# A change to a kernel

A Trainium2 kernel in raw Bass. Each change is traced through the code before it is run; then its result is given, and at the end why.

## The inputs

From the reference program:

~~~python
kernel_name = 'mk_conv_preact_d2_conv_nchw384_r4_29048f'
_drawn_inputs = setup_inputs
def setup_inputs(seed: int=0):
    np.random.seed(seed)
    _w = jnp.asarray
    def _rec_inputs():
        import jax
        import jax.numpy as jnp
        _gk = jax.random.key(seed)
        x = -0.0002221 + 1 * jax.random.normal(jax.random.fold_in(_gk, 1), (4, 96, 32, 32), jnp.float32)
        return x
    x = _rec_inputs()
    def _L0_conv_setup():
        import jax, jax.numpy as jnp
        import numpy as np
        NUM_HEADS = 8
        EPS = 1e-12
        def _l2norm(t):
            n = jnp.sqrt(jnp.sum(t * t, axis=-1, keepdims=True))
            return t / jnp.maximum(n, EPS)
        key = jax.random.key(seed)
        ks = jax.random.split(key, 4)
        c = 96
        x = jax.random.normal(ks[0], (4, c, 32, 32), dtype=jnp.float32)
        qkv_w = jax.random.normal(ks[1], (3 * c, c), dtype=jnp.float32) * (1.0 / np.sqrt(c))
        proj_w = jax.random.normal(ks[2], (c, c), dtype=jnp.float32) * (1.0 / np.sqrt(c))
        proj_b = jax.random.normal(ks[3], (c,), dtype=jnp.float32) * 0.01
        temperature = jnp.ones((NUM_HEADS, 1, 1), dtype=jnp.float32)
        return {'x': x, 'qkv_w': qkv_w, 'proj_w': proj_w, 'proj_b': proj_b, 'temperature': temperature}
    _L0_conv_all = _L0_conv_setup()
    _L0_conv_in = {k: v for k, v in _L0_conv_all.items() if k in ('qkv_w', 'proj_w', 'proj_b', 'temperature')}
    del _L0_conv_all
    def _L1_conv_setup():
        import jax, jax.numpy as jnp
        import numpy as np
        B, DIM, H, W = (2, 96, 64, 64)
        HID = DIM * 1
        P = 8
        key = jax.random.key(seed)
        k0, k1, k2, k3, k4 = jax.random.split(key, 5)
        x = jax.random.normal(k0, (B, DIM, H, W), jnp.float32)
        fft_filter = jax.random.normal(k1, (HID, P, P // 2 + 1), jnp.float32)
        w_in = jax.random.normal(k2, (HID, DIM), jnp.float32) * (1.0 / np.sqrt(DIM))
        w_dw = jax.random.normal(k3, (HID, 1, 3, 3), jnp.float32) * (1.0 / 3.0)
        w_out = jax.random.normal(k4, (DIM, HID // 2), jnp.float32) * (1.0 / np.sqrt(HID // 2))
        return {'x': x, 'fft_filter': fft_filter, 'w_in': w_in, 'w_dw': w_dw, 'w_out': w_out}
    _L1_conv_all = _L1_conv_setup()
    _L1_conv_in = {k: v for k, v in _L1_conv_all.items() if k in ('fft_filter', 'w_in', 'w_dw', 'w_out')}
    del _L1_conv_all
    return {'x': x, 'L0_conv_qkv_w': _L0_conv_in['qkv_w'], 'L0_conv_proj_w': _L0_conv_in['proj_w'], 'L0_conv_proj_b': _L0_conv_in['proj_b'], 'L0_conv_temperature': _L0_conv_in['temperature'], 'L1_conv_fft_filter': _L1_conv_in['fft_filter'], 'L1_conv_w_in': _L1_conv_in['w_in'], 'L1_conv_w_dw': _L1_conv_in['w_dw'], 'L1_conv_w_out': _L1_conv_in['w_out']}
def setup_inputs(seed=0):
    import zlib
    import numpy as np
    out = dict(_drawn_inputs(seed))
    spreads = {'L0_conv_temperature': (1.0, 0.6)}
    factors = {'L0_conv_proj_b': 6.22}
    for name, (base, spread) in spreads.items():
        noise = np.random.default_rng([zlib.crc32(name.encode()), seed]).standard_normal(out[name].shape)
        drawn = base * np.exp(spread * noise) if base else spread * noise
        out[name] = jnp.asarray(drawn.astype(out[name].dtype))
    for name, factor in factors.items():
        out[name] = (out[name] * factor).astype(out[name].dtype)
    return out
~~~

## The kernel

This version passes the check below. Lines that stand in the diff are not repeated here, as marked.

~~~python
import math
from contextlib import ExitStack
import numpy as np
import concourse.bass as bass
from concourse import mybir
ALU = mybir.AluOpType
ACT = mybir.ActivationFunctionType
AX = mybir.AxisListType
F32 = mybir.dt.float32
B, C, H, W = 4, 96, 32, 32
PIX = H * W
HEADS = 8
HD = C // HEADS
GROUP = C // 32
EPS = 1e-5
L2_EPS = 1e-12
P = 8
FREQ = P * P
HALF = PIX // 2
STRIP = 128
STRIPS = HALF // STRIP
GATED = C // 2
# ... lines 23 to 29 stand in the diff
def frequencies():
    own = [(0, 0), (0, 4), (4, 0), (4, 4)]
    pairs = [(ky, kx) for kx in (1, 2, 3) for ky in range(P)] + [(ky, kx) for kx in (0, 4) for ky in (1, 2, 3)]
    return own, pairs
def basis():
    own, pairs = frequencies()
    y, x = np.meshgrid(np.arange(P), np.arange(P), indexing="ij")
    waves, back = [], []
    for ky, kx in own:
        waves.append(np.cos(2 * math.pi * (ky * y + kx * x) / P))
        back.append(1 / FREQ)
    for ky, kx in pairs:
        for wave in (np.cos, np.sin):
            waves.append(wave(2 * math.pi * (ky * y + kx * x) / P))
            back.append(2 / FREQ)
    return np.stack([w.ravel() for w in waves], 1), np.array(back)
def both_patches(block):
    out = np.zeros((2 * FREQ, 2 * FREQ), np.float32)
    out[:FREQ, :FREQ] = block
    out[FREQ:, FREQ:] = block
    return out
def filter_selection():
    own, pairs = frequencies()
    keys = own + [k for k in pairs for _ in range(2)]
    out = np.zeros((P * (P // 2 + 1), 2 * FREQ), np.float32)
    for f, (ky, kx) in enumerate(keys):
        for row in {ky, (-ky) % P} if kx in (0, 4) else {ky}:
            share = 0.5 if kx in (0, 4) and ky not in (0, 4) else 1.0
            out[row * (P // 2 + 1) + kx, f] = out[row * (P // 2 + 1) + kx, FREQ + f] = share
    return out
K_IDENT, K_GROUP, K_MASK, K_DFT, K_BACK, K_SEL = 0, 112, 208, 304, 432, 560
K_EARLY = 208
K_ALL = 688
def constants():
    waves, back = basis()
    out = np.zeros((128, K_ALL), np.float32)
    out[:LANES, K_IDENT:K_IDENT + LANES] = np.eye(LANES)
    out[:C, K_GROUP:K_GROUP + C] = np.kron(np.eye(C // GROUP), np.full((GROUP, GROUP), 1 / GROUP))
    out[:C, K_MASK:K_MASK + C] = MASKED * (1 - np.kron(np.eye(HEADS), np.ones((HD, HD))))
    out[:, K_DFT:K_DFT + 128] = both_patches(waves)
    out[:, K_BACK:K_BACK + 128] = both_patches((waves * back).T)
    out[:P * (P // 2 + 1), K_SEL:K_SEL + 128] = filter_selection()
    return out
def unit_spectrum():
# ... lines 74 to 113 stand in the diff
    with ExitStack() as ctx:
        def sb(name, shape):
            return ctx.enter_context(nc.sbuf_tensor(name, shape, F32))
        def sem(name):
            return ctx.enter_context(nc.semaphore(name))
        X = sb("X", [C, B, PIX])
        XN = sb("XN", [C, B, PIX])
        XNT = sb("XNT", [STRIP, B, 2 * STRIPS, C])
        XF = sb("XF", [C + 1, B, PIX])
        Z = sb("Z", [STRIP, B, 2 * STRIPS, LANES])
        PAD = sb("PAD", [LANES, B, H + 2, PW])
        ACC = sb("ACC", [LANES, B, PIX])
        GE = sb("GE", [GATED, B, PIX])
        GT = sb("GT", [GATED, B, PIX])
        CST = sb("CST", [128, K_ALL])
        WQK = sb("WQK", [C, 2 * C])
        WV = sb("WV", [C, C])
        PRJ = sb("PRJ", [C, C])
        WIN = sb("WIN", [C, C])
        WOUT = sb("WOUT", [GATED, C])
        FLT = sb("FLT", [P * (P // 2 + 1), C])
        FREAL = sb("FREAL", [2 * FREQ, C])
        DW = sb("DW", [LANES, TAPS])
        DIAG = sb("DIAG", [LANES, max(PE_TAPS), LANES])
        PB = sb("PB", [C, 1])
        TEMP = sb("TEMP", [C, 1])
        ONES = sb("ONES", [C, 1])
        MEANW = sb("MEANW", [C, 1])
        POWER = sb("POWER", [C, 2])
# ... lines 143 to 149 stand in the diff
        G = sb("G", [C, B, C])
        TK = sb("TK", [C, B, C])
        QQ = sb("QQ", [C, B, 2 * C])
        NRM = sb("NRM", [C, B, 2])
        RN = sb("RN", [C, B, 2])
        KL = sb("KL", [C, B, C])
        LM = sb("LM", [C, B, C])
        PR = sb("PR", [C, B, C])
        PJ = sb("PJ", [C, B, C])
        Q1 = sb("Q1", [C, B, C])
        A = sb("A", [C, B, C + 1])
# ... lines 161 to 167 stand in the diff
            return ST[:, b, which:which + 1]
        CH = [ctx.enter_context(nc.psum_tensor(f"CH{i}", [128, 512], F32)) for i in range(2)]
        AB = [ctx.enter_context(nc.psum_tensor(f"AB{i}", [128, 512], F32)) for i in range(2)]
        VB = [ctx.enter_context(nc.psum_tensor(f"VB{i}", [128, 512], F32)) for i in range(2)]
        CV = ctx.enter_context(nc.psum_tensor("CV", [128, 2, 512], F32))
        x_in = [sem(f"x_in{b}") for b in range(B)]
        early_in, weights_in, late_in = sem("early_in"), sem("weights_in"), sem("late_in")
# ... lines 175 to 181 stand in the diff
        qk_sum, qk_set, logit_sum = sem("qk_sum"), sem("qk_set"), sem("logit_sum")
        norm_set, rnorm_set, logit_set = sem("norm_set"), sem("rnorm_set"), sem("logit_set")
        kl_set, turned_sum = sem("kl_set"), sem("turned_sum")
        rq_set = sem("rq_set")
        exp_set, attn_set = sem("exp_set"), sem("attn_set")
# ... lines 187 to 192 stand in the diff
        conv_sum, tap_set = sem("conv_sum"), sem("tap_set")
        gelu_set, gate_set = sem("gelu_set"), sem("gate_set")
        stored = sem("stored")
        block = ctx.enter_context(nc.Block())
        @block.sync
        def _(sp):
            sp.dma_start(X[:, 0, :], x[0]).then_inc(x_in[0], 16)
# ... lines 200 to 206 stand in the diff
                    sp.dma_start(out[b][:, HALF * h:HALF * (h + 1)],
                                 X[:, b, HALF * h:HALF * (h + 1)]).then_inc(stored, 16)
            sp.wait_ge(stored, 16 * 2 * B)
        @block.gpsimd
        def _(pool):
            nc.gpsimd.memset(POWER[:], -0.5).then_inc(pool_set, 1)
            nc.gpsimd.memset(ONES[:], 1.0).then_inc(pool_set, 1)
            nc.gpsimd.memset(MEANW[:], 1.0 / PIX).then_inc(pool_set, 1)
            nc.gpsimd.memset(Z[:, :, :, GATED:GELU_AT].rearrange("p b s z -> p (b s) z"),
                             0.0).then_inc(pool_set, 1)
            nc.gpsimd.memset(PAD[:, :, 0::H + 1, :], 0.0).then_inc(pool_set, 1)
# ... lines 218 to 224 stand in the diff
                    nc.gpsimd.tensor_tensor(col(b, RSTD), col(b, VAR), POWER[:, 0:1], ALU.pow).then_inc(rstd_set, 1)
                elif step[0] == "logits":
                    pool.wait_ge(norm_set, b + 1)
                    nc.gpsimd.tensor_tensor(RN[:, b, :], NRM[:, b, :], POWER[:], ALU.pow).then_inc(rnorm_set, 1)
                elif step[0] == "group":
                    pool.wait_ge(var2_set, b + 1)
                    nc.gpsimd.tensor_tensor(col(b, R2), col(b, V2E), POWER[:, 0:1], ALU.pow).then_inc(rstd2_set, 1)
        @block.scalar
        def _(act):
            act.dma_start(WQK[:], wqkT).then_inc(weights_in, 16)
            act.dma_start(WV[:], wv).then_inc(weights_in, 16)
            act.dma_start(PRJ[:], projT).then_inc(weights_in, 16)
            act.dma_start(PB[:], proj_b).then_inc(weights_in, 16)
            act.dma_start(TEMP[:], temp).then_inc(weights_in, 16)
            act.dma_start(WIN[:], w_inT).then_inc(weights_in, 16)
            act.dma_start(CST[:, K_EARLY:K_ALL], consts[:, K_EARLY:K_ALL]).then_inc(late_in, 16)
            act.dma_start(FLT[:], filt).then_inc(late_in, 16)
            act.dma_start(DW[:], w_dw).then_inc(late_in, 16)
            act.dma_start(WOUT[:], w_outT).then_inc(late_in, 16)
            act.dma_start(XF[C:C + 1, :, :].rearrange("p b n -> p (b n)"), unit).then_inc(late_in, 16)
# ... lines 245 to 251 stand in the diff
                    bank = AB[n % 2]
                    n += 1
                    act.wait_ge(a_full, n)
                    bias, func = 0.0, ACT.Copy
                    if step[0] == "turn":
                        dst = XNT[:, b, STRIPS * h:STRIPS * (h + 1), :]
                        src = bank[:, 0:STRIPS * C].rearrange("p (s c) -> p s c", c=C)
                    elif step[0] == "spec":
                        dst, src = XF[0:C, b, HALF * h:HALF * (h + 1)], bank[0:C, :]
                    elif step[0] == "back":
                        if b == 0 and h == 0:
                            act.wait_ge(pool_set, 6)
                        dst = PAD[:, b, 1 + ROWS * h:1 + ROWS * (h + 1), 1:1 + W]
                        src = bank[0:LANES, :].rearrange("c (y x) -> c y x", x=W)
                    else:
                        dst, src = X[:, b, HALF * h:HALF * (h + 1)], bank[0:C, :]
                        bias, func = col(b, BIAS), ACT.Identity
                    nc.scalar.activation(dst, src, func, bias=bias).then_inc(a_free, 1)
                elif step[0] == "norm":
                    act.wait_ge(shift_set, b + 1)
                    nc.scalar.activation(XN[:, b, :], X[:, b, :], ACT.Identity, bias=col(b, SHIFT),
                                         scale=col(b, RSTD)).then_inc(xn_set, 1)
                elif step[0] == "softmax":
# ... lines 275 to 283 stand in the diff
            def then(ins):
                done[0] += 1
# ... lines 286 to 309 stand in the diff
                    dve.wait_ge(shift_set, b + 1)
                    v.tensor_scalar(col(b, MEANXN), MV[:, b, 0:1], col(b, RSTD), col(b, SHIFT),
                                    ALU.mult, ALU.add).then_inc(mean_set, 1)
                    v.tensor_tensor(col(b, STD), col(b, VAR), col(b, RSTD), ALU.mult).then_inc(std_set, 1)
                elif name == "setup":
                    dve.wait_ge(filter_sum, 1)
                    v.tensor_copy(FREAL[:], VB[0][:, 0:C]).then_inc(filter_set, 1)
                    dve.wait_ge(late_in, 16 * 5)
                    for t in range(max(PE_TAPS)):
                        v.tensor_scalar(DIAG[:, t, :], CST[0:LANES, K_IDENT:K_IDENT + LANES], DW[:, t:t + 1],
                                        None, ALU.mult).then_inc(diag_set, 1)
                elif name == "gram":
                    dve.wait_ge(gram_sum, b + 1)
                    v.tensor_copy(G[:, b, :], CV[0:C, 0, 0:C]).then_inc(gram_set, 1)
                    if b == 0:
                        dve.wait_ge(weights_in, 16 * 6)
                    v.tensor_tensor(col(b, BIAS), SG[:, b, 0:1], PB[:], ALU.add).then_inc(bias_set, 1)
                elif name == "project":
                    dve.wait_ge(qk_sum, b + 1)
                    v.tensor_copy(TK[:, b, :], ps[0:C, C:2 * C]).then_inc(qk_set, 1)
                    v.tensor_tensor(QQ[:, b, :], WQK[:], ps[0:C, 0:2 * C], ALU.mult).then_inc(qk_set, 1)
                elif name == "logits":
# ... lines 332 to 337 stand in the diff
                    v.tensor_tensor(col(b, RQ), RN[:, b, 0:1], TEMP[:], ALU.mult).then_inc(rq_set, 1)
                elif name == "softmax":
                    dve.wait_ge(turned_sum, b + 1)
                    dve.wait_ge(rq_set, b + 1)
                    then(v.scalar_tensor_tensor(LM[:, b, :], ps[0:C, 288:288 + C], col(b, RQ),
                                                CST[0:C, K_MASK:K_MASK + C], ALU.mult, ALU.add))
                    v.tensor_reduce(col(b, NMAX), LM[:, b, :], AX.X, ALU.max, negate=True).then_inc(logit_set, 1)
                elif name == "attend":
# ... lines 346 to 351 stand in the diff
                    dve.wait_ge(m_sum, b + 1)
                    dve.wait_ge(std_set, b + 1)
                    v.scalar_tensor_tensor(AT[:, b, :], CST[0:C, K_IDENT:K_IDENT + C], col(b, STD),
                                           ps[0:C, 192:192 + C], ALU.mult, ALU.add).then_inc(a_set, 1)
                    v.scalar_tensor_tensor(A[:, b, 0:C], CST[0:C, K_IDENT:K_IDENT + C], col(b, STD),
                                           ps[0:C, 96:96 + C], ALU.mult, ALU.add).then_inc(a_set, 1)
                elif name == "second":
                    dve.wait_ge(ag_sum, b + 1)
                    v.tensor_tensor(AGA[:, b, :], AT[:, b, :], ps[0:C, 288:288 + C], ALU.mult).then_inc(aga_set, 1)
                elif name == "square":
                    dve.wait_ge(square_sum, b + 1)
                    then(v.tensor_scalar(S2[:, b, 0:1], ps[0:C, 384:385], PB[:, 0:1], None, ALU.add))
                    then(v.tensor_tensor(col(b, TT), S2[:, b, 0:1], ps[0:C, 384:385], ALU.add))
                    v.scalar_tensor_tensor(S2[:, b, 1:2], col(b, TT), PB[:, 0:1], ps[0:C, 385:386],
# ... lines 366 to 377 stand in the diff
                    dve.wait_ge(bt_sum, b + 1)
                    v.tensor_copy(BT[:, b, :], ps[0:C + 1, 0:C]).then_inc(bt_set, 1)
                elif name == "filter":
                    h, n = step[2], through(V_STEPS, step)
                    dve.wait_ge(v_full, n)
                    if b == 0 and h == 0:
                        dve.wait_ge(filter_set, 1)
                    zs = Z[:, b, STRIPS * h:STRIPS * (h + 1), :]
                    for first, at in ((0, 0), (GATED, GELU_AT)):
                        ins = v.tensor_tensor(
                            zs[:, :, at:at + GATED],
                            VB[(n - 1) % 2][:, 0:STRIPS * C].rearrange("p (s c) -> p s c", c=C)[
                                :, :, first:first + GATED],
                            FREAL[:, first:first + GATED].unsqueeze(1).broadcast_to([2 * FREQ, STRIPS, GATED]),
# ... lines 392 to 418 stand in the diff
                    h, n = step[2], through(A_STEPS, step)
                    bank = AB[(n - 1) % 2]
                    if n > 2:
                        pe.wait_ge(a_free, n - 2)
                    if name == "turn":
                        pe.wait_ge(xn_set, b + 1)
                        for s in range(STRIPS):
                            at = HALF * h + STRIP * s
                            ins = nc.tensor.transpose(bank[:, C * s:C * (s + 1)], XN[:, b, at:at + STRIP], ident)
                    elif name == "spec":
                        pe.wait_ge(a_free, through(A_STEPS, ("turn", b, h)))
                        if b == 0 and h == 0:
                            pe.wait_ge(late_in, 16 * 5)
                        for s in range(STRIPS):
                            ins = mm(bank[0:C, STRIP * s:STRIP * (s + 1)], XNT[:, b, STRIPS * h + s, :],
                                     CST[:, K_DFT:K_DFT + 128])
                    elif name == "back":
                        pe.wait_ge(v_free, through(V_STEPS, ("filter", b, h)))
                        if b == 0 and h == 0:
                            pe.wait_ge(pool_set, 4)
                        rows = bank[0:LANES, :].rearrange("c (y s x) -> c s y x", s=STRIPS, x=P)
                        for s in range(STRIPS):
                            ins = mm(rows[:, s], Z[:, b, STRIPS * h + s, :], CST[:, K_BACK:K_BACK + 128])
                    else:
# ... lines 443 to 449 stand in the diff
                    ins.then_inc(a_full, 1)
                elif name == "stats":
                    pe.wait_ge(stats_set, b + 1)
                    if b == 0:
                        pe.wait_ge(early_in, 16)
                    mm(CV[0:C, 1, 2 * b:2 * b + 2], group, MV[:, b, :]).then_inc(group_mean, 1)
                elif name == "gram":
                    pe.wait_ge(a_free, through(A_STEPS, ("turn", b, 1)))
                    if b:
                        pe.wait_ge(gram_set, b)
                    for s in range(2 * STRIPS):
                        ins = mm(CV[0:C, 0, 0:C], XNT[:, b, s, :], XNT[:, b, s, :], start=(s == 0),
                                 stop=(s == 2 * STRIPS - 1))
                    ins.then_inc(gram_sum, 1)
                elif name == "setup":
                    pe.wait_ge(late_in, 16 * 5)
                    mm(VB[0][:, 0:C], CST[0:P * (P // 2 + 1), K_SEL:K_SEL + 128], FLT[:]).then_inc(filter_sum, 1)
                elif name == "project":
                    pe.wait_ge(gram_set, b + 1)
                    if b == 0:
                        pe.wait_ge(weights_in, 16 * 6)
                        pe.wait_ge(pool_set, 3)
                    if b >= 2:
                        pe.wait_ge(bt_set, b - 1)
                    mm(ps[0:C, 0:2 * C], G[:, b, :], WQK[:]).then_inc(qk_sum, 1)
                elif name == "logits":
                    pe.wait_ge(qk_set, 2 * (b + 1))
                    mm(ps[0:C, 384:385], QQ[:, b, 0:C], ONES[:])
                    mm(ps[0:C, 385:386], QQ[:, b, C:2 * C], ONES[:])
                    mm(ps[0:C, 192:192 + C], TK[:, b, :], WQK[:, 0:C]).then_inc(logit_sum, 1)
                elif name == "softmax":
                    pe.wait_ge(kl_set, b + 1)
                    mm(ps[0:C, 288:288 + C], KL[:, b, :], ident).then_inc(turned_sum, 1)
                elif name == "attend":
                    pe.wait_ge(attn_set, b + 1)
                    mm(ps[0:C, 0:C], PR[:, b, :], PJ[:, b, :]).then_inc(q1_sum, 1)
                elif name == "mix":
                    pe.wait_ge(q1_set, b + 1)
                    mm(ps[0:C, 192:192 + C], WV[:], Q1[:, b, :])
                    mm(ps[0:C, 96:96 + C], Q1[:, b, :], WV[:]).then_inc(m_sum, 1)
                elif name == "second":
                    pe.wait_ge(a_set, 2 * (b + 1))
                    pe.wait_ge(mean_set, b + 1)
                    mm(ps[0:C, 384:385], AT[:, b, :], col(b, MEANXN))
                    mm(ps[0:C, 288:288 + C], G[:, b, :], AT[:, b, :]).then_inc(ag_sum, 1)
                elif name == "square":
                    pe.wait_ge(aga_set, b + 1)
                    mm(ps[0:C, 385:386], AGA[:, b, :], MEANW[:]).then_inc(square_sum, 1)
                elif name == "group":
# ... lines 499 to 505 stand in the diff
                    pe.wait_ge(bt_set, b + 1)
                    pe.wait_ge(a_free, through(A_STEPS, ("spec", b, h)))
                    pe.wait_ge(filter_set, 1)
                    if n > 2:
                        pe.wait_ge(v_free, n - 2)
                    for s in range(STRIPS):
                        at = HALF * h + STRIP * s
# ... lines 513 to 531 stand in the diff
    from concourse.bass_utils import run_bass_kernel_spmd
    f32 = np.float32
    qkv = np.asarray(inputs["L0_conv_qkv_w"])
    w_out = np.asarray(inputs["L1_conv_w_out"])
    gates_first = np.r_[GATED:C, 0:GATED]
    dw = np.zeros((LANES, TAPS), f32)
    dw[:GATED] = np.asarray(inputs["L1_conv_w_dw"]).reshape(C, TAPS)[GATED:]
    dw[GELU_AT:] = np.asarray(inputs["L1_conv_w_dw"]).reshape(C, TAPS)[:GATED]
    x = np.asarray(inputs["x"]).reshape(B, C, 2, ROWS, STRIPS, P).transpose(0, 1, 2, 4, 3, 5)
    arrays = {
        "x": x.reshape(B, C, PIX),
        "wqkT": qkv[:2 * C].T,
        "wv": qkv[2 * C:],
        "projT": np.asarray(inputs["L0_conv_proj_w"]).T,
        "proj_b": np.asarray(inputs["L0_conv_proj_b"]).reshape(C, 1),
        "temp": np.repeat(np.asarray(inputs["L0_conv_temperature"]).reshape(HEADS), HD).reshape(C, 1),
        "filt": np.asarray(inputs["L1_conv_fft_filter"]).reshape(C, P * (P // 2 + 1)).T[:, gates_first],
        "w_inT": np.asarray(inputs["L1_conv_w_in"]).T[:, gates_first],
        "w_outT": w_out.T,
        "w_dw": dw,
        "consts": constants(),
        "unit": unit_spectrum(),
    }
    arrays = {f"in_{k}": np.ascontiguousarray(v) for k, v in arrays.items()}
    nc = bacc.Bacc("TRN2", target_bir_lowering=False, num_devices=1)
    args = [nc.dram_tensor(k, v.shape, mybir.dt.from_np(v.dtype), kind="ExternalInput").ap()
            for k, v in arrays.items()]
    out = nc.dram_tensor("out", [B, C, PIX], F32, kind="ExternalOutput").ap()
    build(nc, *args, out)
    r = run_bass_kernel_spmd(nc, [arrays], core_ids=[0])
    got = np.asarray(r.results[0]["out"])
    return got.reshape(B, C, 2, STRIPS, ROWS, P).transpose(0, 1, 2, 4, 3, 5).reshape(B, C, H, W)
~~~

## The check

Each version is built for the chip and then run in the instruction-level simulator with its race detector on. The run must end, and the outputs must be finite and agree with the reference within bounds. A version can fail by a data race, a semaphore race, a deadlock, NaN or inf, wrong values, a read of memory that it has not written, or a refusal by the build. The simulator fills memory that was never written with NaN and refuses most reads of bytes that still belong to an earlier tile. The race detector takes semaphore waits and drains, with what follows from them, as order. Queue order serves between TensorE's matmuls and transposes, except in the row-tile case below; on another engine it does not order a compute instruction's write after an earlier compute instruction's read, whatever the distance. It also counts as data races, when nothing orders them, two engines on one PSUM bank and 32-partition quadrant, reads included; two matmuls from different row tiles of one tiling mode into one bank and quadrant; and two Pool instructions in which different Q7 cores both read or both write the same 16 partitions, the cores being counted from each operand's start partition. A wait on an engine's compute instruction covers its earlier compute instructions. Most reads of SBUF or PSUM bytes last written under another tensor's name are refused, padding included.

## Change 1, to the kernel above

~~~diff
--- before.py
+++ after.py
@@ -23,7 +23,8 @@
 GELU_AT = 64
 LANES = GELU_AT + GATED
 TAPS = 9
-PE_TAPS = (1, 1, 1, 1)
+PE_TAPS = (2, 2, 3, 3)
+PARTS = (1, 1, 1, 2)
 PW = W + 2
 ROWS = H // 2
 MASKED = -1e30
@@ -74,40 +75,47 @@
     out = np.zeros((1, B * PIX), np.float32)
     out[0, ::FREQ] = FREQ
     return out
-def weave(chain, fill):
-    out, done = [], 0
-    for n, step in enumerate(chain):
-        out.append(step)
-        upto = (n + 1) * len(fill) // len(chain)
-        out += fill[done:upto]
-        done = upto
-    return out
-CHAIN = ("project", "logits", "softmax", "attend", "mix", "second", "square", "group", "fold")
-def make_order():
-    def head(b):
-        return [("turn", b, 0), ("turn", b, 1), ("gram", b)]
-    def chains(*images):
-        return [(s, b) for s in CHAIN for b in images]
-    def spectrum(b):
-        return [("spec", b, 0), ("spec", b, 1)]
-    def front(b):
-        return [("filter", b, 0), ("filter", b, 1), ("back", b, 0), ("back", b, 1), ("conv", b)]
-    def taps(b):
-        return [("tap", b, t) for t in range(PE_TAPS[b], TAPS)]
-    def rear(b):
-        return [("gate", b), ("final", b, 0), ("final", b, 1)]
-    order = [("stats", 0), ("var", 0), ("norm", 0), ("stats", 1), ("var", 1), ("norm", 1)] + head(0)
-    order += [("stats", 2), ("var", 2), ("norm", 2)] + head(1) + [("setup", 0), ("stats", 3), ("var", 3), ("norm", 3)]
-    order += weave(chains(0, 1), spectrum(0) + head(2) + spectrum(1) + head(3) + spectrum(2))
-    order += weave(chains(2, 3), front(0) + taps(0)[:4] + front(1) + spectrum(3) + taps(0)[4:])
-    order += weave(taps(1), rear(0) + front(2))
-    order += weave(taps(2), rear(1) + front(3))
-    order += weave(taps(3), rear(2)) + rear(3)
-    return order
-ORDER = make_order()
-A_STEPS = [s for s in ORDER if s[0] in ("turn", "spec", "back", "final")]
-V_STEPS = [s for s in ORDER if s[0] == "filter"]
-T_STEPS = [s for s in ORDER if s[0] == "tap"]
+def steps(text):
+    return [(w.split(".")[0], *map(int, w.split(".")[1:])) for w in text.split()]
+PE_ORDER = steps("""
+    stats.0 stats.1 turn.0.0 turn.0.1 setup.0 stats.2 turn.1.0 turn.1.1 gram.0 gram.1 project.0 turn.2.0
+    project.1 logits.0 turn.2.1 logits.1 stats.3 spec.0.0 softmax.0 gram.2 softmax.1 spec.0.1 attend.0
+    turn.3.0 mix.0 attend.1 turn.3.1 second.0 mix.1 spec.1.0 square.0 second.1 spec.1.1 group.0 square.1
+    gram.3 group.1 fold.0 spec.2.0 project.2 filter.0.0 logits.2 fold.1 filter.0.1 project.3 back.0.0
+    back.0.1 logits.3 softmax.2 filter.1.0 filter.1.1 softmax.3 conv.0.0 attend.2 conv.0.1 mix.2
+    spec.2.1 back.1.0 second.2 attend.3 back.1.1 square.2 spec.3.0 conv.1.0 group.2 spec.3.1 mix.3
+    conv.1.1 fold.2 second.3 filter.2.0 filter.2.1 square.3 back.2.0 group.3 back.2.1 conv.2.0 conv.2.1
+    fold.3 final.0.0 filter.3.0 filter.3.1 back.3.0 back.3.1 conv.3.0 conv.3.1 final.0.1 final.1.0
+    final.1.1 final.2.0 final.2.1 final.3.0 final.3.1
+""")
+ACT_ORDER = steps("""
+    norm.0 norm.1 turn.0.0 turn.0.1 turn.1.0 turn.1.1 norm.2 turn.2.0 turn.2.1 spec.0.0 softmax.0 norm.3
+    softmax.1 spec.0.1 turn.3.0 turn.3.1 spec.1.0 spec.1.1 spec.2.0 back.0.0 back.0.1 softmax.2
+    softmax.3 spec.2.1 back.1.0 back.1.1 spec.3.0 spec.3.1 gelu.0.0 gelu.0.1 back.2.0 back.2.1 gelu.1.0
+    gelu.1.1 final.0.0 back.3.0 back.3.1 gelu.2.0 gelu.2.1 final.0.1 final.1.0 gelu.3.0 final.1.1
+    final.2.0 final.2.1 gelu.3.1 final.3.0 final.3.1
+""")
+DVE_ORDER = steps("""
+    half.0 stats.0 half.1 var.0 stats.1 norm.0 var.1 half.2 norm.1 half.3 stats.2 stats.3 var.2 setup.0
+    norm.2 gram.0 gram.1 project.0 project.1 logits.0 logits.1 scale.0 var.3 scale.1 softmax.0 norm.3
+    attend.0 softmax.1 gram.2 q1.0 attend.1 mix.0 q1.1 second.0 mix.1 square.0 second.1 group.0 square.1
+    weigh.0 gram.3 group.1 fold.0 weigh.1 project.2 filter.0.0 fold.1 logits.2 filter.0.1 scale.2
+    project.3 logits.3 softmax.2 scale.3 filter.1.0 attend.2 filter.1.1 softmax.3 q1.2 attend.3
+    tap.0.2.0 mix.2 tap.0.3.0 second.2 tap.0.4.0 square.2 q1.3 tap.0.5.0 group.2 tap.0.6.0 mix.3 weigh.2
+    tap.0.7.0 fold.2 second.3 tap.0.8.0 filter.2.0 tap.1.2.0 square.3 filter.2.1 tap.1.3.0 tap.1.4.0
+    group.3 tap.1.5.0 weigh.3 tap.1.6.0 gate.0.0 tap.1.7.0 fold.3 tap.1.8.0 tap.2.3.0 filter.3.0
+    tap.2.4.0 filter.3.1 tap.2.5.0 gate.0.1 tap.2.6.0 gate.1.0 tap.2.7.0 gate.1.1 tap.2.8.0 tap.3.3.0
+    tap.3.4.0 gate.2.0 tap.3.5.0 gate.2.1 tap.3.6.0 tap.3.7.0 tap.3.8.0 tap.3.3.1 tap.3.4.1 gate.3.0
+    tap.3.5.1 tap.3.6.1 tap.3.7.1 tap.3.8.1 gate.3.1
+""")
+A_STEPS = [s for s in PE_ORDER if s[0] in ("turn", "spec", "back", "final")]
+V_STEPS = [s for s in PE_ORDER if s[0] == "filter"]
+TAP_STEPS = [s for s in DVE_ORDER if s[0] == "tap"]
+CONV_STEPS = [s for s in PE_ORDER if s[0] == "conv"]
+GELU_STEPS = [s for s in ACT_ORDER if s[0] == "gelu"]
+GATE_STEPS = [s for s in DVE_ORDER if s[0] == "gate"]
+def last_tap(b, h, t=TAPS - 1):
+    return ("tap", b, t, h if PARTS[b] == 2 else 0)
 def through(steps, step):
     return steps.index(step) + 1
 def build(nc, x, wqkT, wv, projT, proj_b, temp, filt, w_inT, w_outT, w_dw, consts, unit, out):
@@ -143,7 +151,7 @@
         WARM = sb("WARM", [1, 2])
         BN = sb("BN", [C, B, 2, 6])
         MV = sb("MV", [C, B, 2])
-        SG = sb("SG", [C, B, 2])
+        SG = sb("SG", [C, B, 1])
         ST = sb("ST", [C, B, 16])
         NEGVAR, VAR, RSTD, STD, SHIFT, MEANXN, BIAS, RQ, NMAX, SUM, RSUM, TT, NV2, V2E, R2 = (
             range(15))
@@ -161,7 +169,6 @@
         AT = sb("AT", [C, B, C])
         AGA = sb("AGA", [C, B, C])
         S2 = sb("S2", [C, B, 2])
-        SG2 = sb("SG2", [C, B, 2])
         WI = sb("WI", [C, B, C])
         BT = sb("BT", [C + 1, B, C])
         def col(b, which):
@@ -175,7 +182,9 @@
         pool_set = sem("pool_set")
         diag_set, filter_sum, filter_set = sem("diag_set"), sem("filter_sum"), sem("filter_set")
         v_done = sem("v_done")
+        half_set = sem("half_set")
         stats_set, group_mean = sem("stats_set"), sem("group_mean")
+        sg_set = sem("sg_set")
         shift_set, std_set, bias_set = sem("shift_set"), sem("std_set"), sem("bias_set")
         var_set, rstd_set, xn_set, mean_set = sem("var_set"), sem("rstd_set"), sem("xn_set"), sem("mean_set")
         gram_sum, gram_set = sem("gram_sum"), sem("gram_set")
@@ -187,6 +196,7 @@
         q1_sum, q1_set, m_sum, a_set = sem("q1_sum"), sem("q1_set"), sem("m_sum"), sem("a_set")
         ag_sum, aga_set, square_sum, s2_set = sem("ag_sum"), sem("aga_set"), sem("square_sum"), sem("s2_set")
         group2_sum, var2_set, rstd2_set, wi_set = sem("group2_sum"), sem("var2_set"), sem("rstd2_set"), sem("wi_set")
+        column_set = sem("column_set")
         bt_sum, bt_set = sem("bt_sum"), sem("bt_set")
         a_full, a_free = sem("a_full"), sem("a_free")
         v_full, v_free = sem("v_full"), sem("v_free")
@@ -200,7 +210,7 @@
             sp.dma_start(CST[:, 0:K_EARLY], consts[:, 0:K_EARLY]).then_inc(early_in, 16)
             for b in range(1, B):
                 sp.dma_start(X[:, b, :], x[b]).then_inc(x_in[b], 16)
-            for step in ORDER:
+            for step in ACT_ORDER:
                 if step[0] == "final":
                     _, b, h = step
                     sp.wait_ge(a_free, through(A_STEPS, step))
@@ -218,7 +228,7 @@
             nc.gpsimd.memset(PAD[:, :, 1:H + 1, 0::PW - 1], 0.0).then_inc(pool_set, 1)
             pool.wait_ge(pool_set, 2)
             nc.gpsimd.tensor_tensor(WARM[:, 1:2], ONES[0:1, 0:1], POWER[0:1, 0:1], ALU.pow)
-            for step in ORDER:
+            for step in DVE_ORDER:
                 b = step[1]
                 if step[0] == "var":
                     pool.wait_ge(var_set, b + 1)
@@ -245,7 +255,7 @@
             act.wait_ge(pool_set, 1)
             nc.scalar.activation(WARM[:, 0:1], POWER[0:1, 0:1], ACT.Exp)
             n = 0
-            for step in ORDER:
+            for step in ACT_ORDER:
                 b = step[1]
                 if step[0] in ("turn", "spec", "back", "final"):
                     h = step[2]
@@ -275,9 +285,11 @@
                     act.wait_ge(logit_set, b + 1)
                     nc.scalar.activation(PR[:, b, :], LM[:, b, :], ACT.Exp, bias=col(b, NMAX),
                                          accum_out=col(b, SUM)).then_inc(exp_set, 1)
-                elif step[0] == "gate":
-                    act.wait_ge(tap_set, through(T_STEPS, ("tap", b, TAPS - 1)))
-                    nc.scalar.activation(GE[:, b, :], ACC[GELU_AT:LANES, b, :], ACT.Gelu).then_inc(gelu_set, 1)
+                elif step[0] == "gelu":
+                    h = step[2]
+                    act.wait_ge(tap_set, through(TAP_STEPS, last_tap(b, h)))
+                    part = slice(HALF * h, HALF * (h + 1))
+                    nc.scalar.activation(GE[:, b, part], ACC[GELU_AT:LANES, b, part], ACT.Gelu).then_inc(gelu_set, 1)
         @block.vector
         def _(dve):
             done = [0]
@@ -286,24 +298,26 @@
                 ins.then_inc(v_done, 1)
                 dve.wait_ge(v_done, done[0])
             v = nc.vector
-            for step in ORDER:
+            for step in DVE_ORDER:
                 name, b = step[0], step[1]
                 ps = CH[b % 2]
-                if name == "stats":
+                if name == "half":
                     dve.wait_ge(x_in[b], 16)
-                    for h in range(2):
-                        ins = v.bn_stats(BN[:, b, h, :], X[:, b, HALF * h:HALF * (h + 1)])
-                        then(ins)
+                    v.bn_stats(BN[:, b, 0, :], X[:, b, 0:HALF]).then_inc(half_set, 1)
+                elif name == "stats":
+                    v.bn_stats(BN[:, b, 1, :], X[:, b, HALF:PIX]).then_inc(half_set, 1)
+                    dve.wait_ge(half_set, 2 * (b + 1))
                     then(v.bn_aggr(MV[:, b, :], BN[:, b, :, :].rearrange("p h s -> p (h s)")))
                     v.scalar_tensor_tensor(MV[:, b, 1:2], MV[:, b, 0:1], MV[:, b, 0:1], MV[:, b, 1:2],
                                            ALU.mult, ALU.add).then_inc(stats_set, 1)
                 elif name == "var":
                     dve.wait_ge(group_mean, b + 1)
-                    then(v.tensor_copy(SG[:, b, :], CV[0:C, 1, 2 * b:2 * b + 2]))
-                    then(v.scalar_tensor_tensor(col(b, NEGVAR), SG[:, b, 0:1], SG[:, b, 0:1], SG[:, b, 1:2],
-                                                ALU.mult, ALU.subtract))
+                    mean, square = CV[0:C, 1, 2 * b:2 * b + 1], CV[0:C, 1, 2 * b + 1:2 * b + 2]
+                    then(v.tensor_scalar(col(b, NEGVAR), mean, mean, square, ALU.mult, ALU.subtract))
                     v.tensor_scalar(col(b, VAR), col(b, NEGVAR), -1.0, EPS, ALU.mult, ALU.add).then_inc(var_set, 1)
+                    v.tensor_copy(SG[:, b, 0:1], mean).then_inc(sg_set, 1)
                 elif name == "norm":
+                    dve.wait_ge(sg_set, b + 1)
                     dve.wait_ge(rstd_set, b + 1)
                     v.scalar_tensor_tensor(col(b, SHIFT), SG[:, b, 0:1], -1.0, col(b, RSTD),
                                            ALU.mult, ALU.mult).then_inc(shift_set, 1)
@@ -332,6 +346,7 @@
                     dve.wait_ge(logit_sum, b + 1)
                     v.tensor_scalar(NRM[:, b, :], ps[0:C, 384:386], L2_EPS * L2_EPS, None,
                                     ALU.max).then_inc(norm_set, 1)
+                elif name == "scale":
                     dve.wait_ge(rnorm_set, b + 1)
                     v.tensor_scalar(KL[:, b, :], ps[0:C, 192:192 + C], RN[:, b, 1:2], None,
                                     ALU.mult).then_inc(kl_set, 1)
@@ -346,6 +361,7 @@
                     dve.wait_ge(exp_set, b + 1)
                     then(v.reciprocal(col(b, RSUM), col(b, SUM)))
                     v.tensor_scalar(PJ[:, b, :], PRJ[:], col(b, RSUM), None, ALU.mult).then_inc(attn_set, 1)
+                elif name == "q1":
                     dve.wait_ge(q1_sum, b + 1)
                     v.tensor_copy(Q1[:, b, :], ps[0:C, 0:C]).then_inc(q1_set, 1)
                 elif name == "mix":
@@ -366,12 +382,12 @@
                                            ALU.mult, ALU.add).then_inc(s2_set, 1)
                 elif name == "group":
                     dve.wait_ge(group2_sum, b + 1)
-                    then(v.tensor_copy(SG2[:, b, :], ps[0:C, 480:482]))
-                    then(v.scalar_tensor_tensor(col(b, NV2), SG2[:, b, 0:1], SG2[:, b, 0:1], SG2[:, b, 1:2],
-                                                ALU.mult, ALU.subtract))
+                    mean, square = ps[0:C, 480:481], ps[0:C, 481:482]
+                    then(v.tensor_scalar(col(b, NV2), mean, mean, square, ALU.mult, ALU.subtract))
                     v.tensor_scalar(col(b, V2E), col(b, NV2), -1.0, EPS, ALU.mult, ALU.add).then_inc(var2_set, 1)
-                    v.tensor_scalar(A[:, b, C:C + 1], SG2[:, b, 0:1], -1.0, PB[:, 0:1],
-                                    ALU.mult, ALU.add).then_inc(wi_set, 1)
+                    v.tensor_scalar(A[:, b, C:C + 1], mean, -1.0, PB[:, 0:1],
+                                    ALU.mult, ALU.add).then_inc(column_set, 1)
+                elif name == "weigh":
                     dve.wait_ge(rstd2_set, b + 1)
                     v.tensor_scalar(WI[:, b, :], WIN[:], col(b, R2), None, ALU.mult).then_inc(wi_set, 1)
                 elif name == "fold":
@@ -392,27 +408,34 @@
                             ALU.mult)
                     ins.then_inc(v_free, 1)
                 elif name == "tap":
-                    t, n = step[2], through(T_STEPS, step)
-                    first = t == PE_TAPS[b]
-                    if first:
-                        dve.wait_ge(conv_sum, b + 1)
+                    t, part = step[2:]
+                    rows = H // PARTS[b]
+                    y = rows * part
+                    acc = ACC[:, b, W * y:W * (y + rows)].rearrange("c (y x) -> c y x", x=W)
+                    if t == PE_TAPS[b]:
+                        dve.wait_ge(conv_sum, through(CONV_STEPS, ("conv", b, part if PARTS[b] == 2 else 1)))
+                        before = (CV[0:LANES, part, :] if PARTS[b] == 2 else
+                                  CV[0:LANES, :, :].rearrange("c h n -> c (h n)")).rearrange(
+                                      "c (y x) -> c y x", x=W)
                     else:
-                        dve.wait_ge(tap_set, through(T_STEPS, ("tap", b, t - 1)))
-                    acc = ACC[:, b, :].rearrange("c (y x) -> c y x", x=W)
-                    before = CV[0:LANES, :, :].rearrange("c h (y x) -> c (h y) x", x=W) if first else acc
+                        dve.wait_ge(tap_set, through(TAP_STEPS, ("tap", b, t - 1, part)))
+                        before = acc
                     dy, dx = divmod(t, 3)
-                    v.scalar_tensor_tensor(acc, PAD[:, b, dy:dy + H, dx:dx + W], DW[:, t:t + 1], before,
-                                           ALU.mult, ALU.add).then_inc(tap_set, 1)
+                    v.scalar_tensor_tensor(acc, PAD[:, b, y + dy:y + dy + rows, dx:dx + W], DW[:, t:t + 1],
+                                           before, ALU.mult, ALU.add).then_inc(tap_set, 1)
                 elif name == "gate":
-                    dve.wait_ge(gelu_set, b + 1)
-                    v.tensor_tensor(GT[:, b, :], GE[:, b, :], ACC[0:GATED, b, :], ALU.mult).then_inc(gate_set, 1)
+                    h = step[2]
+                    dve.wait_ge(gelu_set, through(GELU_STEPS, ("gelu", b, h)))
+                    part = slice(HALF * h, HALF * (h + 1))
+                    v.tensor_tensor(GT[:, b, part], GE[:, b, part], ACC[0:GATED, b, part],
+                                    ALU.mult).then_inc(gate_set, 1)
         @block.tensor
         def _(pe):
             def mm(o, lhsT, rhs, start=True, stop=True):
                 return nc.tensor.matmul(o, lhsT, rhs, start=start, stop=stop)
             ident = CST[0:C, K_IDENT:K_IDENT + C]
             group = CST[0:C, K_GROUP:K_GROUP + C]
-            for step in ORDER:
+            for step in PE_ORDER:
                 name, b = step[0], step[1]
                 ps = CH[b % 2]
                 if name in ("turn", "spec", "back", "final"):
@@ -443,7 +466,7 @@
                         if b == 0 and h == 0:
                             pe.wait_ge(bias_set, B)
                         mm(bank[0:C, :], AT[:, b, :], XN[:, b, HALF * h:HALF * (h + 1)], stop=False)
-                        pe.wait_ge(gate_set, b + 1)
+                        pe.wait_ge(gate_set, through(GATE_STEPS, ("gate", b, h)))
                         ins = mm(bank[0:C, :], WOUT[:],
                                  GT[:, b, :].rearrange("p (h y s x) -> p h s y x", h=2, y=ROWS, x=P)[:, h],
                                  start=False)
@@ -499,7 +522,8 @@
                     pe.wait_ge(s2_set, b + 1)
                     mm(ps[0:C, 480:482], group, S2[:, b, :]).then_inc(group2_sum, 1)
                 elif name == "fold":
-                    pe.wait_ge(wi_set, 2 * (b + 1))
+                    pe.wait_ge(column_set, b + 1)
+                    pe.wait_ge(wi_set, b + 1)
                     mm(ps[0:C + 1, 0:C], A[:, b, :], WI[:, b, :]).then_inc(bt_sum, 1)
                 elif name == "filter":
                     h, n = step[2], through(V_STEPS, step)
@@ -513,19 +537,19 @@
                         ins = mm(VB[(n - 1) % 2][:, C * s:C * (s + 1)], XF[:, b, at:at + STRIP], BT[:, b, :])
                     ins.then_inc(v_full, 1)
                 elif name == "conv":
+                    h = step[2]
                     pe.wait_ge(a_free, through(A_STEPS, ("back", b, 1)))
                     if b == 0:
                         pe.wait_ge(gram_set, B)
-                        pe.wait_ge(var_set, B)
+                        pe.wait_ge(sg_set, B)
                         pe.wait_ge(diag_set, max(PE_TAPS))
                     else:
-                        pe.wait_ge(tap_set, through(T_STEPS, ("tap", b - 1, PE_TAPS[b - 1])))
-                    for h in range(2):
-                        for t in range(PE_TAPS[b]):
-                            dy, dx = divmod(t, 3)
-                            ins = mm(CV[0:LANES, h, :], DIAG[:, t, :],
-                                     PAD[:, b, ROWS * h + dy:ROWS * (h + 1) + dy, dx:dx + W],
-                                     start=(t == 0), stop=(t == PE_TAPS[b] - 1))
+                        pe.wait_ge(tap_set, through(TAP_STEPS, last_tap(b - 1, h, PE_TAPS[b - 1])))
+                    for t in range(PE_TAPS[b]):
+                        dy, dx = divmod(t, 3)
+                        ins = mm(CV[0:LANES, h, :], DIAG[:, t, :],
+                                 PAD[:, b, ROWS * h + dy:ROWS * (h + 1) + dy, dx:dx + W],
+                                 start=(t == 0), stop=(t == PE_TAPS[b] - 1))
                     ins.then_inc(conv_sum, 1)
 def kernel(**inputs):
     import concourse.bacc as bacc
~~~

### Trace

1. Hunks in order.
- `PE_TAPS` becomes (2,2,3,3) and `PARTS` (1,1,1,2) is new. They touch `DIAG` (3 slots), conv and tap counts.
- `ORDER` is replaced by `PE_ORDER`, `ACT_ORDER` and `DVE_ORDER`; A_STEPS, V_STEPS, TAP_STEPS, CONV_STEPS, GELU_STEPS and GATE_STEPS come from them.
- `SG` shrinks to one column and `SG2` goes. Semaphores `half_set`, `sg_set` and `column_set` appear.
- SP follows ACT_ORDER, Pool follows DVE_ORDER, ACT follows ACT_ORDER; Gelu is cut into halves.
- DVE: `half` and `stats` are separated; `var` and `group` take pointer scalars from PSUM; `scale`, `q1` and `weigh` become steps; taps have parts; gates have halves.
- PE: `final`, `fold` and `conv` waits change; each conv step does one half of `CV`.

2. Evacuation order of the AB banks. ACT waits `act.wait_ge(a_full, n)` with its own count, so its bank steps must follow PE's sequence. PE: turn 0.0, 0.1, 1.0, 1.1, 2.0, 2.1, spec 0.0, 0.1, turn 3.0, 3.1, spec 1.0, 1.1, 2.0, back 0.0, 0.1, spec 2.1, back 1.0, 1.1, spec 3.0, 3.1, back 2.0, 2.1, final 0.0, back 3.0, 3.1, final 0.1 to 3.1. ACT_ORDER filtered gives the same list. The banks agree.

3. `half` and `stats` on DVE. The lines are `v.bn_stats(BN[:, b, 0, :], ...).then_inc(half_set, 1)` in `half`, and in `stats` `v.bn_stats(BN[:, b, 1, :], ...).then_inc(half_set, 1)` followed by `dve.wait_ge(half_set, 2 * (b + 1))` and `bn_aggr` over both halves of `BN[:, b]`. Does 2(b+1) always include the two instructions of image b?
DVE_ORDER begins half.0 stats.0 half.1 var.0 stats.1 norm.0 var.1 half.2 norm.1 half.3 stats.2 stats.3.
- half.0 makes 1, stats.0 makes 2; wait 2 covers both.
- half.1 makes 3, stats.1 makes 4; wait 4 covers both.
- half.2 makes 5, half.3 makes 6, stats.2's own bn_stats makes 7; the wait is 2·3 = 6.
- stats.3's bn_stats makes 8; wait 8 covers all.
At stats.2 the wait is met when half.3 completes, one instruction before the writer of `BN[:, 2, 1, :]`. A wait covers compute instructions up to the one that met it, not a later one.

4. Does anything else order that write before the `bn_aggr` of image 2? Between the two lies only the wait for 6. The `then` wrapper waits on `v_done` after `bn_aggr`, not before it. No cross-engine wait sits there. The Trainium skill's VectorE page states that the pipeline drain does not make a same-engine read-after-write safe, and that consecutive DVE operations without a semaphore were seen to read stale data. So `bn_aggr` reads six columns of `BN[:, 2, 1, :]` that the preceding `bn_stats` writes, unordered. This is a data race on every schedule as far as declared order goes.

5. Could it rather be a semaphore race? All `half_set` increments come from DVE, in its program order, and the sixth can only be half.3. The wait has a determined meaning; it is merely one short. The finding is an unordered memory access.

6. `CV` bank 1: PE stats.b writes columns 2b..2b+1 while DVE `var` reads others in the same bank. stats.1 waits `stats_set` 2, signalled after var.0 on DVE. stats.2 waits 3, after var.1. stats.3 waits 4, signalled before var.2, which looks exposed. But PE reaches stats.3 after logits.1, which waits `qk_set` 4 from DVE project.1, later than var.2. That orders it. conv.0.0 waits `gram_set` 4 and `sg_set` 4, after all reads of both banks.

7. New operands. `v.tensor_scalar(col(b, NEGVAR), mean, mean, square, ALU.mult, ALU.subtract)` gives mean² − square with one PSUM tensor input and two PSUM pointer scalars of one dtype. The Trainium skill's PSUM page says pointer scalars do not count against the single PSUM tensor input. `SG[:, b, 0:1]` is written before `norm` waits `sg_set`; the later BIAS read on DVE follows that wait. No fault.

8. CH banks. project.2 waits `bt_set` 1 and project.3 waits 2; PE has fold.0 before project.2 and fold.1 before project.3, and DVE has the matching folds earlier than project.2 and project.3. `fold` now waits `column_set` and `wi_set`, each counted once per image, and DVE's `group` increments the first before `weigh` the second. `scale` precedes `softmax` on DVE for every image. These waits meet.

9. Taps and convs. Image 0 has DIAG taps 0, 1 and DVE taps 2 to 8; image 3 has 0 to 2 on PE and 3 to 8 twice on DVE. `diag_set` reaches 3, equal to `max(PE_TAPS)`. conv.1.0 waits tap.0.2.0, the only reader of image 0's `CV`; conv.3.h waits tap.2.3.0. tap.3.3.0 reads bank 0 after conv.3.0, while conv.3.1 writes bank 1, a different bank. Gelu and gate halves use the list position of the last tap of the covering part. No fault.

10. Deadlock across lists, at the tight spots: ACT has softmax.0 ahead of norm.3, and DVE has softmax.0 ahead of norm.3 as well, with var.3 after logits.1 as PE's stats.3 is. PE's logits.2 ahead of fold.1 matches DVE, since project.2 on DVE precedes both. final.0.0 on PE precedes filter.3.0; DVE has gate.0.0 before filter.3.0, and gate.0.0 needs gelu.0.0 after tap.0.8.0, all earlier. No cycle is found.

11. Weighing: the only fault found is step 3's, early in the run and independent of data. The values could even come out right, but the detector takes waits and drains as order, and the wait stops at half.3. The forecast is a data race on `BN[:, 2, 1, :]` between stats.2's `bn_stats` and its `bn_aggr`.

Verdict before the run: it fails with a data race (chance of passing: 4 in 100).

### Result

The version failed with a data race.

~~~text
RaceCondition: Single-core race (core 0)
READ(BN) without proper synchronization with prior op WRITE(BN) which is DVE instruction #23, but this READ is only synchronized with DVE instructions through #22.
Prior Instruction I-262 : DVE BNStats out=[dt.float32@BN_set+30:[[48, 96], [1, 6]]] in=[dt.float32@X_set+2560:[[4096, 96], [1, 512]]]  update:S[half_set]++1
Current Instruction I-264 : DVE BNStatsAggregate wait:S[half_set]>=6 out=[dt.float32@MV_set+4:[[8, 96], [1, 2]]] in=[dt.float32@BN_set+24:[[48, 96], [1, 12]]]  update:S[v_done]++1
~~~

## Trying a fix

Step 3 of the trace found this fault. BN_set+30 is BN[:, 2, 1, :], written by I-262 as DVE #23; I-264's half_set>=6 reaches only #22, half.3. The count must follow DVE_ORDER: 2, 4, 7 and 8 for stats.0 to stats.3.

~~~diff
--- before.py
+++ after.py
@@ -111,4 +111,5 @@
 A_STEPS = [s for s in PE_ORDER if s[0] in ("turn", "spec", "back", "final")]
 V_STEPS = [s for s in PE_ORDER if s[0] == "filter"]
+HALF_STEPS = [s for s in DVE_ORDER if s[0] in ("half", "stats")]
 TAP_STEPS = [s for s in DVE_ORDER if s[0] == "tap"]
 CONV_STEPS = [s for s in PE_ORDER if s[0] == "conv"]
@@ -307,5 +308,5 @@
                 elif name == "stats":
                     v.bn_stats(BN[:, b, 1, :], X[:, b, HALF:PIX]).then_inc(half_set, 1)
-                    dve.wait_ge(half_set, 2 * (b + 1))
+                    dve.wait_ge(half_set, through(HALF_STEPS, step))
                     then(v.bn_aggr(MV[:, b, :], BN[:, b, :, :].rearrange("p h s -> p (h s)")))
                     v.scalar_tensor_tensor(MV[:, b, 1:2], MV[:, b, 0:1], MV[:, b, 0:1], MV[:, b, 1:2],
~~~

Each stats step now waits for its own bn_stats and every earlier half_set increment, so bn_aggr reads ordered data. The seventh increment is issued before the wait for 7, so no deadlock arises; the eighth follows that wait. The remaining risk is a second fault hidden by this early stop, in the reordered lists, the PSUM pointer scalars or the split taps. A recount of their waits shows none, so passing is likely. Chance of passing: 87 in 100.

The patched version passed the check.

The run confirms that the race goes when the wait in `stats` counts by the position of its own step among the `half` and `stats` steps of `DVE_ORDER` and that nothing hidden behind it fails this check; the patched version was not run on a chip. It cures the fault and keeps the whole change. The wait of stats.2 also covers half.3, which `bn_aggr` does not read, but half.3 is ahead of the needed write on the same engine, so any wait that covers that write covers half.3 too. The printed lines show no second place to mend.

## Why change 1 failed

The case turns on what a count can prove: a wait covers the compute instruction that met it and the earlier compute ones on that engine, and never a later one. The check states that a wait on a compute instruction covers the engine's earlier compute instructions, and the message shows this wait ending at #22, one short of the write, #23. Before the change each `bn_stats` went through `then`, which waited on `v_done` at a running count, so no reordering could leave it short.

A chip may be exposed too: the stale same-engine reads that the Trainium skill's VectorE page reports were measured on other instructions than these two. Stale columns would give wrong statistics; this was not run on a chip.

The trace in hindsight. The forecast was right, and steps 3 and 4 decided it: the first by the count, the second by showing that nothing else orders the pair.

Step 9 is false in saying that the gate halves use the list position of the last tap: of the two only `gelu` waits on `tap_set`, and `gate` waits on `gelu_set` at the position of its own gelu, which covers the tap in turn, so the finding of no fault stands. In step 10, "PE's logits.2 ahead of fold.1 matches DVE" is not so as to order, since `DVE_ORDER` has fold.1 ahead of logits.2; the reason given, that project.2 on DVE precedes both, is right and there is no cycle.

The patched version keeps the order lists and shows that the doubts about PSUM pointer scalars, bank sharing, taps and deadlock in steps 6 to 10 close under the check. Step 10 sampled only the tight spots.

To carry over: when a reordering lets one kind of producer run ahead, recount every wait on a semaphore that two kinds of instruction share, and check that the increment meeting it comes from the needed writer or a later compute instruction of the same engine, or that something else orders the pair.
